# A change to a kernel

A Trainium2 kernel in Tile. Each change is traced through the code before it is run; then its result is given, and at the end why.

## The inputs

From the reference program:

~~~python
kernel_name = 'mk_adj_preln_d1_adj_256_d506c4'
def setup_inputs(seed: int = 0):
    np.random.seed(seed)
    _w = jnp.asarray
    def _rec_inputs():
        import jax
        import jax.numpy as jnp
        _gk = jax.random.key(seed)
        x = 7.22e-05 + 1 * jax.random.normal(jax.random.fold_in(_gk, 1), (32, 512, 256), jnp.float32)
        _a = jax.random.bernoulli(jax.random.fold_in(_gk, 2), 0.015625, (32, 512, 512))
        _a = jnp.logical_or(_a, jnp.swapaxes(_a, -1, -2))
        _a = jnp.logical_or(_a, jnp.eye(512, dtype=bool))
        _af = _a.astype(jnp.float32)
        adj = _af
        return x, adj
    x, adj = _rec_inputs()
    def _L0_gnn_setup():
        import jax, jax.numpy as jnp
        import numpy as np
        from jax import lax
        DIM = 256
        EPS = 1e-05
        def _bn(h, g, b, m, v):
            scale = g / jnp.sqrt(v + EPS)
            return h * scale[None, :, None] + (b - m * scale)[None, :, None]
        def _conv1d(h, w, pad):
            return lax.conv_general_dilated(h, w, window_strides=(1,), padding=[(pad, pad)], dimension_numbers=('NCH', 'OIH', 'NCH'))
        key = jax.random.key(seed)
        ks = jax.random.split(key, 16)
        bs, n, d = (16, 2048, DIM)
        s = 0.05
        return {'x': jax.random.normal(ks[0], (bs, n, d), jnp.float32), 'mask': jnp.ones((bs, n, n), jnp.float32), 'w_se': jax.random.normal(ks[1], (3, d), jnp.float32) * s, 'b_se': jnp.zeros((3,), jnp.float32), 'conv1_w': jax.random.normal(ks[2], (d, d, 1), jnp.float32) * s, 'bn1_g': jnp.ones((d,), jnp.float32), 'bn1_b': jnp.zeros((d,), jnp.float32), 'bn1_m': jnp.zeros((d,), jnp.float32), 'bn1_v': jnp.ones((d,), jnp.float32), 'conv2_w': jax.random.normal(ks[3], (d, d, 17), jnp.float32) * s, 'bn2_g': jnp.ones((d,), jnp.float32), 'bn2_b': jnp.zeros((d,), jnp.float32), 'bn2_m': jnp.zeros((d,), jnp.float32), 'bn2_v': jnp.ones((d,), jnp.float32), 'w_msg': jax.random.normal(ks[4], (d, d), jnp.float32) * s, 'b_msg': jnp.zeros((d,), jnp.float32), 'w_ih': jax.random.normal(ks[5], (3 * d, 2 * d), jnp.float32) * s, 'b_ih': jnp.zeros((3 * d,), jnp.float32), 'w_hh': jax.random.normal(ks[6], (3 * d, d), jnp.float32) * s, 'b_hh': jnp.zeros((3 * d,), jnp.float32)}
    _L0_gnn_all = _L0_gnn_setup()
    _L0_gnn_in = {k: v for k, v in _L0_gnn_all.items() if k in ('w_se', 'b_se', 'conv1_w', 'bn1_g', 'bn1_b', 'bn1_m', 'bn1_v', 'conv2_w', 'bn2_g', 'bn2_b', 'bn2_m', 'bn2_v', 'w_msg', 'b_msg', 'w_ih', 'b_ih', 'w_hh', 'b_hh', )}
    del _L0_gnn_all
    return {
        "x": x,
        "adj": adj,
        "L0_gnn_w_se": _L0_gnn_in["w_se"],
        "L0_gnn_b_se": _L0_gnn_in["b_se"],
        "L0_gnn_conv1_w": _L0_gnn_in["conv1_w"],
        "L0_gnn_bn1_g": _L0_gnn_in["bn1_g"],
        "L0_gnn_bn1_b": _L0_gnn_in["bn1_b"],
        "L0_gnn_bn1_m": _L0_gnn_in["bn1_m"],
        "L0_gnn_bn1_v": _L0_gnn_in["bn1_v"],
        "L0_gnn_conv2_w": _L0_gnn_in["conv2_w"],
        "L0_gnn_bn2_g": _L0_gnn_in["bn2_g"],
        "L0_gnn_bn2_b": _L0_gnn_in["bn2_b"],
        "L0_gnn_bn2_m": _L0_gnn_in["bn2_m"],
        "L0_gnn_bn2_v": _L0_gnn_in["bn2_v"],
        "L0_gnn_w_msg": _L0_gnn_in["w_msg"],
        "L0_gnn_b_msg": _L0_gnn_in["b_msg"],
        "L0_gnn_w_ih": _L0_gnn_in["w_ih"],
        "L0_gnn_b_ih": _L0_gnn_in["b_ih"],
        "L0_gnn_w_hh": _L0_gnn_in["w_hh"],
        "L0_gnn_b_hh": _L0_gnn_in["b_hh"],
    }
~~~

## The kernel

This version passes the check below. Parts that the changes do not touch are left out, as marked.

~~~python
from contextlib import ExitStack, contextmanager
from functools import partial
import numpy as np
import concourse.bass as bass
import concourse.tile as tile
from concourse import mybir
from concourse.masks import make_identity
from concourse._compat import with_exitstack
FP = mybir.dt.float32
AF = mybir.ActivationFunctionType
ALU = mybir.AluOpType
P = 128
LN_EPS = 1e-5
BN_EPS = 1e-5
VEC = ["b_ih", "b_hh", "bn1_g", "bn1_b", "bn1_m", "bn1_v", "bn2_g", "bn2_b", "bn2_m", "bn2_v"]
V = 64
L = 80
UNITS = L // 2
ROWS = 2 * UNITS
def dft_constants(taps, tokens):
    u = np.arange(L)[:, None]
    f = np.arange(1, UNITS)[None, :]
# ... lines 23 to 39 left out
    pieces, spans = [], []
    for r in range(0, len(rows), P):
        first, last = r // ROWS, (r + P - 1) // ROWS
        spans.append((max(0, first * V - taps // 2), min(tokens, last * V - taps // 2 + L)))
        pieces.append(rows[r : r + P, slice(*spans[-1])])
    groups = np.zeros((P, ROWS))
    for q in range(4):
# ... lines 47 to 64 left out
):
    nc = tc.nc
    B, N, D = x.shape
    KT = w2T.shape[1]
    PAD = KT // 2
    NS = w_seT.shape[1]
    DC = D // P
    NC = N // P
    G = 3 * D
    W = N // V
    GB = P // W
    NG = B // GB
    K3 = 3
    consts = ctx.enter_context(tc.tile_pool(name="consts", bufs=1))
    dram = ctx.enter_context(tc.tile_pool(name="dram", bufs=1, space=bass.MemoryType.DRAM))
    psum = ctx.enter_context(tc.tile_pool(name="psum", bufs=8, space=bass.MemoryType.PSUM))
    pools = {}
    outer = ExitStack()
    work = pools["work"] = outer.enter_context(tc.tile_pool(name="work", bufs=2, reuse_waits="tile"))
    early = outer.enter_context(tc.tile_pool(name="early", bufs=1, reuse_waits="tile"))
    wts = outer.enter_context(tc.tile_pool(name="wts", bufs=3, reuse_waits="tile"))
    def bank(name):
        return psum.tile([P, N], FP, tag="bank", name=name)
    X, ADJ, XN, HT, HQ, H1, MSG, A, NMP, ST, SL, SR = ({} for _ in range(12))
    XP, HP, NP, CP, YT, RZ, NT, OUT, AT, TS, MS = ({} for _ in range(11))
    def load_rows(dst, src, queue):
        for g in range(4):
            queue.dma_start(dst[32 * g : 32 * (g + 1)], src[64 * g : 64 * (g + 1)].rearrange("(e i) o -> i e o", e=DC))
    def load_x(b, queue=nc.sync):
        X[b] = pools["ahead" if b == GB else "first"].tile([P, NC, D], FP, tag="x", name=f"x_{b}", bufs=1 if b == GB else 3)
        queue.dma_start(X[b], x[b].rearrange("(c p) d -> p c d", p=P))
    ident = consts.tile([P, P], FP, name="ident")
    make_identity(nc, ident)
    minus_half = consts.tile([P, 8], FP, name="minus_half")
# ... lines 99 to 101 left out
    vec = consts.tile([P, ncol], FP, name="vec")
    nc.scalar.dma_start(vec, vecs)
    w1 = early.tile([P, DC, D], FP, name="w1")
    fwd = early.tile([P, 2 * L], FP, name="fwd")
    taps = early.tile([P, ROWS], FP, name="taps")
    back = consts.tile([P, back_np.shape[1]], FP, name="back")
    GC = G // P
    at, cols, n = {}, {}, 0
    for name in VEC:
        w = GC if name in ("b_ih", "b_hh") else DC
        cols[name] = slice(n, n + w)
        at[name] = vec[:, cols[name]]
        n += w
    brz = consts.tile([P, 2 * DC], FP, name="brz")
    vech = consts.tile([P, ncol], FP, name="vech")
    b_in, b_hn = (vech[:, cols[name]][:, 2 * DC :] for name in ("b_ih", "b_hh"))
    vec2 = early.tile([P, DC, ncol], FP, name="vec2")
    scale2, shift2 = (consts.tile([P, DC], FP, name=f"bn2_{k}") for k in ("scale", "shift"))
    def load_vectors():
        for g in range(4):
            c0 = 64 * (g % 2)
            nc.sync.dma_start(vec2[32 * g : 32 * (g + 1)], vecs[c0 : c0 + 64].rearrange("(e i) c -> i e c", e=DC))
    def vectors():
        for h in range(2):
            rows = slice(64 * h, 64 * (h + 1))
            nc.gpsimd.tensor_copy(vech[rows].rearrange("p (m e) -> p e m", e=DC),
                                  vec2[rows].rearrange("p e (m h) -> p e m h", h=2)[..., h])
        for name in VEC:
            at[name] = vech[:, cols[name]]
        nc.gpsimd.tensor_add(brz, at["b_ih"][:, : 2 * DC], at["b_hh"][:, : 2 * DC])
        batch_norm("bn2", scale2, shift2, nc.gpsimd)
    def batch_norm(k, scale, shift, engine):
        engine.tensor_scalar(scale, at[k + "_v"], BN_EPS, None, op0=ALU.add)
        nc.gpsimd.tensor_tensor(scale, scale, minus_half[:, :DC], op=ALU.pow)
        engine.tensor_mul(scale, scale, at[k + "_g"])
        engine.tensor_mul(shift, at[k + "_m"], scale)
        engine.tensor_sub(shift, at[k + "_b"], shift)
    def by_parity(t):
        return t.rearrange("p (q i) -> p i q", i=DC)
    scale1, shift1 = (consts.tile([P, DC], FP, name=f"bn1_{k}") for k in ("scale", "shift"))
    row1 = [bank(f"row1_{i}") for i in range(2)]
    shift1_row = early.tile([P, D], FP, name="shift1_row")
    def bn1_row(i, v, ones, diags):
        for c in range(DC):
            diag = diags[:, i, c, :]
            nc.scalar.activation(diag, ident, AF.Copy, scale=v[:, c : c + 1])
            nc.tensor.matmul(row1[i][:, c * P : (c + 1) * P], ones, diag, start=True, stop=True)
    def load_w1():
        t = W2P["w1"] = pools["gen"].tile([P, PI, D], FP, tag="w2p", name="w1_in", bufs=2)
        load_rows(t[:, :DC], w1T, nc.sync)
    def scale_w1():
        t = W2P.pop("w1")
        for c in range(DC):
            nc.vector.tensor_mul(w1[:, c, :].rearrange("p (i q) -> p i q", i=DC), by_parity(t[:, c, :]),
                                 by_parity(row1[0][:, :D]))
    def shift_w1():
        nc.scalar.copy(shift1_row.rearrange("p (i q) -> p i q", i=DC), by_parity(row1[1][:, :D]))
    wmsg = early.tile([P, DC, D + NS], FP, name="wmsg")
    bmsg = early.tile([P, D + NS], FP, name="bmsg")
    load_weights = [
        partial(nc.sync.dma_start, back, nc.inline_tensor(back_np, name="dft_back").ap()),
        partial(load_rows, wmsg[:, :, :D], w_msgT, nc.sync),
        partial(load_rows, wmsg[:, :, D:], w_seT, nc.sync),
        partial(nc.sync.dma_start, bmsg[:, :D], b_msg.to_broadcast([P, D])),
        partial(nc.sync.dma_start, bmsg[:, D:], b_se.rearrange("t o -> o t").to_broadcast([P, NS])),
        load_vectors,
        vectors,
    ]
    fl = early.tile([P, NC, 32], FP, name="fl")
    fr = early.tile([P, NC, 4, 32], FP, name="fr")
# ... lines 172 to 175 left out
    WD = dram.tile([ROWS, D * D + 4 * D], FP, name="wd")
    YD = [dram.tile([P, ROWS, D], FP, name=f"yd_{g}") for g in range(NG)]
    HD = [dram.tile([P, DC, N], FP, name=f"hd_{b}") for b in range(B)]
    ND = [dram.tile([P, DC, N], FP, name=f"nd_{b}") for b in range(B)]
    WS = [dram.tile([P, 7, 3, P], FP, name=f"ws_{k}") for k in range(K3)]
    QI = D // 4
    PI = 8
    SI = 4
    W2P, WST, STATS = {}, {}, {}
    def load_taps(gen, pc, queue=nc.gpsimd):
        t = W2P[pc] = gen.tile([P, PI, D], FP, tag="w2p", name=f"w2p_{pc}", bufs=2)
        src = w2T.rearrange("(q i) k o -> q k i o", q=4)[:, :, PI * pc : PI * (pc + 1)]
        for q in range(4):
            queue.dma_start(t[32 * q : 32 * q + 16], src[q, 0:16])
        queue.dma_start(t[16::32], src[:, 16])
    def weights_to_freq(gen, pc, i):
        per = N // D
        s = i % SI
        if s == 0:
            for q in range(4):
                WST[q] = gen.tile([ROWS, SI, D], FP, tag="wst", name=f"wst_{pc}_{i}_{q}", bufs=8)
        ps = []
        for q in range(4):
            p = bank(f"pw_{pc}_{i}_{q}")
            nc.tensor.matmul(p[:ROWS, :], taps[32 * q : 32 * q + KT, :],
                             W2P[pc][32 * q : 32 * q + KT, i : i + per, :], start=True, stop=True)
            ps.append(p)
        for q in range(4):
            dst = WST[q][:, s : s + per, :]
            src = ps[q][:ROWS, :].rearrange("r (i d) -> r i d", d=D)
            if (pc or i >= SI) and (q == 3 or (q == 1 and s == 0)):
                nc.vector.tensor_copy(dst, src)
            else:
                nc.scalar.copy(dst, src)
        if s + per == SI:
# ... lines 211 to 213 left out
    def halves(t):
        return t.rearrange("p (g e i) -> p e g i", g=4, e=DC)
    def by_half(t):
        return t.rearrange("p (e g i) -> p e g i", g=4, e=DC)
    def statistics(b):
        stats = work.tile([P, NC, 6], FP, tag="stats", name=f"stats_{b}")
        mv = work.tile([P, NC, 2], FP, tag="mv", name=f"mv_{b}")
        for c in range(NC):
            nc.vector.bn_stats(stats[:, c, :], X[b][:, c, :])
        for c in range(NC):
            nc.vector.bn_aggr(mv[:, c, :], stats[:, c, :])
        rstd = work.tile([P, NC], FP, tag="rstd", name=f"rstd_{b}")
        STATS[b] = mv, rstd
        nc.vector.tensor_scalar(rstd, mv[:, :, 1], LN_EPS, None, op0=ALU.add)
        nc.gpsimd.tensor_tensor(rstd, rstd, minus_half[:, :NC], op=ALU.pow)
    def normalise(b, by_scalar=False):
        mv, rstd = STATS.pop(b)
        XN[b] = pools["first"].tile([P, NC, D], FP, tag="xn", name=f"xn_{b}", bufs=2)
        if by_scalar:
            shift = work.tile([P, NC], FP, tag="shift", name=f"shift_{b}")
            nc.vector.scalar_tensor_tensor(shift, mv[:, :, 0], -1.0, rstd, op0=ALU.mult, op1=ALU.mult)
        for c in range(NC):
            dst, src = by_half(XN[b][:, c, :]), halves(X[b][:, c, :])
            if by_scalar:
                nc.scalar.activation(dst, src, AF.Identity, bias=shift[:, c : c + 1], scale=rstd[:, c : c + 1])
            else:
                nc.vector.tensor_scalar(dst, src, mv[:, c, 0:1], rstd[:, c : c + 1], op0=ALU.subtract, op1=ALU.mult)
        del X[b]
    def transpose_h(b):
        HT[b] = work.tile([P, DC, N], FP, tag="hT", name=f"hT_{b}")
        for dc in range(DC):
            p = bank(f"phT_{b}_{dc}")
            for c in range(NC):
                nc.tensor.transpose(p[:, c * P : (c + 1) * P], XN[b][:, c, dc * P : (dc + 1) * P], ident)
            if b == 0 and dc > 0:
                nc.scalar.activation(HT[b][:, dc, :], p, AF.Relu)
            else:
                nc.vector.tensor_scalar(HT[b][:, dc, :], p, 0.0, None, op0=ALU.max)
        nc.sync.dma_start(HD[b], HT[b])
        del XN[b]
    def conv1(b):
        H1[b] = pools["first"].tile([P, NC, D], FP, tag="h1", name=f"h1_{b}", bufs=2)
# ... lines 256 to 266 left out
        if b % GB != GB - 1:
            del HT[b]
    def windows_to_freq(b, xf):
        w0 = (b % GB) * W
        per = 2
        for ic in range(DC):
            for c0 in range(0, NC, per):
# ... lines 274 to 277 left out
                w = w0 + 2 * c0
                nc.scalar.copy(xf[:, ic, :, w : w + 2 * per],
                               p[:, : per * 2 * L].rearrange("p (w f) -> p f w", f=L))
        del H1[b]
    WT, WSUM, BOTH = {}, {}, {}
    def load_unit(g, u, pool=wts):
        t = WT[g, u] = pool.tile([P, 2, DC, D], FP, tag="wt", name=f"wt_{g}_{u}")
        for k in range(2):
            nc.sync.dma_start(t[:, k], WD[2 * u + k, : D * D].rearrange("(p i o) -> p i o", i=DC, o=D))
    def sum_unit(pw, g, u):
        t = WSUM[g, u] = pw.tile([P, DC, D], FP, tag="wsum", name=f"wsum_{g}_{u}", bufs=2)
        nc.gpsimd.tensor_tensor(t, WT[g, u][:, 0], WT[g, u][:, 1], op=ALU.add)
    def factors_of(xf, u):
        return xf[:, :, 2 * u, :], xf[:, :, 2 * u + 1, :]
    def prepare(pw, g, u, xf):
        if (g, u) not in WT:
            load_unit(g, u)
        if u > 0:
            if (g, u) not in WSUM:
                sum_unit(pw, g, u)
            re, im = factors_of(xf, u)
            both = BOTH[g, u] = pw.tile([P, DC, P], FP, tag="both", name=f"both_{g}_{u}", bufs=2)
            nc.gpsimd.tensor_tensor(both, re, im, op=ALU.add)
    def product(pw, g, u, xf, later=None):
        if u > 0 and (g, u) not in BOTH or (g, u) not in WT:
            prepare(pw, g, u, xf)
        wt = WT.pop((g, u))
        re, im = factors_of(xf, u)
        wr, wi = wt[:, 0], wt[:, 1]
        y = pw.tile([P, 2, D], FP, tag="y", name=f"y_{g}_{u}", bufs=3)
        p = bank(f"py_{g}_{u}")
        k1, k2 = p[:, :D], p[:, D:]
        if u == 0:
            terms = [(k1, re, wr), (k2, im, wi)]
        else:
            both, wsum = BOTH.pop((g, u)), WSUM.pop((g, u))
            k3 = bank(f"py2_{g}_{u}")[:, :D]
# ... lines 315 to 319 left out
        if u == 0:
            nc.scalar.copy(y_re, halves(k1))
            nc.scalar.copy(y_im, halves(k2))
        else:
            nc.scalar.copy(y_re, halves(k1))
            nc.scalar.mul(y_im, halves(k1), -2.0)
            nc.vector.tensor_sub(y_re, y_re, halves(k2))
            nc.vector.tensor_add(y_im, y_im, halves(k3))
        store = partial(nc.scalar.dma_start, YD[g][:, 2 * u : 2 * u + 2, :], y)
        if later is None:
            store()
        else:
            later.append(store)
    def load_adj(b):
        ADJ[b] = pools["nodes"].tile([P, N // 32, P], FP, tag="adj", name=f"adj_{b}", bufs=2)
        rows = adj[b].rearrange("(j r) (g m) -> g r j m", r=32, g=4)
        for g in range(4):
            nc.sync.dma_start(ADJ[b][32 * g : 32 * (g + 1)], rows[g])
    def load_h(b):
        HT[b] = work.tile([P, DC, N], FP, tag="hT", name=f"hT2_{b}")
        nc.sync.dma_start(HT[b], HD[b])
    def by_chunk(t):
        return t.rearrange("p (g c k) -> p c g k", g=4, c=NC)
    def chunks(t):
        return t.rearrange("p (c g k) -> p c g k", g=4, c=NC)
    def by_chunks(b):
        HQ[b] = work.tile([P, DC, N], FP, tag="hq", name=f"hq_{b}", bufs=2)
        for ic in range(DC):
            nc.scalar.copy(chunks(HQ[b][:, ic, :]), by_chunk(HT[b][:, ic, :]))
        del HT[b]
    def message(b, halves=range(2)):
        if 0 in halves:
            MSG[b] = pools["nodes"].tile([P, NC, D], FP, tag="msg", name=f"msg_{b}", bufs=3)
            ST[b] = pools["nodes"].tile([P, 2, NC, NS], FP, tag="st", name=f"st_{b}", bufs=2)
        hq = HQ[b]
        h = NC // 2
        for c0 in (h * k for k in halves):
            m = MSG[b][:, c0 : c0 + h, :]
            for j in range(h):
                c = c0 + j
                p = bank(f"pm_{b}_{c}")
                for ic in range(DC):
                    nc.tensor.matmul(p[:, : D + NS], hq[:, ic, c * P : (c + 1) * P], wmsg[:, ic, :],
                                     start=(ic == 0), stop=(ic == DC - 1))
                nc.vector.tensor_add(ST[b][:, 0, c, :], p[:, D : D + NS], bmsg[:, D:])
                nc.vector.tensor_add(m[:, j, :], p[:, :D], bmsg[:, :D])
            nc.scalar.activation(m, m, AF.Relu)
        if 1 in halves:
            del HQ[b]
    def features(b):
        st = ST.pop(b)
        nc.vector.tensor_mul(st[:, 1], st[:, 0], st[:, 0])
        s1, s2 = (st[:, k, :, None, :].to_broadcast([P, NC, 4, NS]) for k in range(2))
        nc.vector.tensor_copy(fl[:, :, :NS], st[:, 0])
        nc.vector.tensor_copy(fl[:, :, NS : 2 * NS], st[:, 1])
        nc.vector.tensor_scalar(fr[:, :, :, :NS], s1, 2.0, None, op0=ALU.mult)
        nc.vector.tensor_scalar(fr[:, :, :, 2 * NS : 3 * NS], s2, -1.0, None, op0=ALU.mult)
    def factors(b):
        p = bank(f"psl_{b}")
        nc.tensor.transpose(p[:, :P], fl.rearrange("p c k -> p (c k)"), ident)
        t = SL[b] = pools["nodes"].tile([P, P], FP, tag="sl", name=f"sl_{b}", bufs=2)
        nc.scalar.copy(t, p[:, :P])
        p = bank(f"psr_{b}")
        for c in range(NC):
            nc.tensor.transpose(p[:, c * P : (c + 1) * P], fr[:, c].rearrange("p g k -> p (g k)"), ident)
        t = SR[b] = pools["nodes"].tile([P, N], FP, tag="sr", name=f"sr_{b}", bufs=2)
        nc.scalar.copy(by_chunk(t), chunks(p))
    def turn(b, mcs):
        for mc in mcs:
            at = AT[b, mc] = pools["nodes"].tile([P, N], FP, tag="at", name=f"at_{b}_{mc}", bufs=2)
            nc.vector.transpose(at.rearrange("p (j k) -> p j k", k=32), ADJ[b][:, :, 32 * mc : 32 * (mc + 1)])
        if NC - 1 in mcs:
            del ADJ[b]
    def exponents(b):
        A[b] = pools["nodes"].tile([P, NC, N], FP, tag="A", name=f"A_{b}", bufs=2)
        sl, sr = SL.pop(b), SR.pop(b)
        pd = [bank(f"pd_{b}_{mc}") for mc in range(NC)]
        for mc in range(NC):
            rows = slice(32 * mc, 32 * mc + 3 * NS)
            nc.tensor.matmul(pd[mc], sl[rows, :], sr[rows, :], start=True, stop=True)
        for mc in range(NC):
            nc.scalar.activation(A[b][:, mc, :], pd[mc], AF.Exp)
    def masked(b, mcs):
        for mc in mcs:
            nc.vector.tensor_mul(A[b][:, mc, :], A[b][:, mc, :], AT.pop((b, mc)))
    H = N // 2
    def quads(t, width):
        return [t[:, 2 * k : 2 * k + 2, width * j : width * (j + 1)] for k in range(2) for j in range(2)]
    def affinity_sums(b):
        b11, b12, b21, b22 = quads(A[b], H)
        t = TS[b] = pools["nodes"].tile([P, 3, 2, H], FP, tag="ts", name=f"ts_{b}", bufs=1)
        sub = ALU.subtract
        nc.gpsimd.tensor_tensor(t[:, 0], b22, b12, op=sub)
        nc.gpsimd.tensor_tensor(b12, b12, b11, op=sub)
        nc.gpsimd.tensor_tensor(t[:, 1], b22, b12, op=sub)
        nc.gpsimd.tensor_tensor(t[:, 2], b21, t[:, 1], op=sub)
    def message_sums(b):
        a11, a21, a12, a22 = quads(MSG[b], P)
        t = MS[b] = pools["nodes"].tile([P, 3, 2, P], FP, tag="ms", name=f"ms_{b}", bufs=1)
        sub = ALU.subtract
        nc.gpsimd.tensor_tensor(t[:, 0], a11, a21, op=sub)
        nc.gpsimd.tensor_tensor(a21, a21, a22, op=ALU.add)
        nc.gpsimd.tensor_tensor(t[:, 1], a21, a11, op=sub)
        nc.gpsimd.tensor_tensor(t[:, 2], a12, t[:, 1], op=sub)
    def aggregate(b):
        NMP[b] = work.tile([P, DC, N], FP, tag="nmp", name=f"nmp_{b}", bufs=1)
        for dc in range(DC):
            p = bank(f"pn_{b}_{dc}")
            for mc in range(NC):
                nc.tensor.matmul(p, MSG[b][:, mc, dc * P : (dc + 1) * P], A[b][:, mc, :],
                                 start=(mc == 0), stop=(mc == NC - 1))
            nc.scalar.copy(NMP[b][:, dc, :], p)
        del MSG[b], A[b]
    def aggregate7(b):
        m11, s1, m12, m22 = quads(MSG.pop(b), P)
        b11, t1, b21, b22 = quads(A.pop(b), H)
        (s3, s2, s4), (t3, t2, t4) = ([t[:, n] for n in range(3)] for t in (MS.pop(b), TS.pop(b)))
        nmp = NMP[b] = work.tile([P, DC, N], FP, tag="nmp", name=f"nmp_{b}", bufs=1)
        c11, c12, c21, c22 = (nmp[:, i, H * j : H * (j + 1)] for i in range(2) for j in range(2))
        p1 = pools["nodes"].tile([P, H], FP, tag="p7", name=f"p7_{b}", bufs=2)
        def add_product(bk, left, right, first):
            for k in range(2):
                nc.tensor.matmul(bk, left[:, k, :], right[:, k, :], start=(first and k == 0), stop=(k == 1),
                                 skip_group_check=True)
        x, y, z = (bank(f"pn{k}_{b}")[:, :H] for k in range(3))
        add_product(x, m11, b11, True)
        nc.scalar.copy(p1, x)
        add_product(y, s2, t2, True)
        nc.scalar.copy(c12, y)
        add_product(z, s1, t1, True)
        nc.scalar.copy(c21, z)
        add_product(x, m12, b21, False)
        nc.scalar.copy(c11, x)
        add_product(y, s3, t3, False)
        nc.scalar.copy(c22, y)
        nc.vector.tensor_add(c12, c12, p1)
        nc.vector.tensor_add(c22, c22, p1)
        nc.vector.tensor_add(c22, c22, c21)
        add_product(z, s4, b22, False)
        nc.vector.tensor_add(c12, c12, z)
        add_product(y, m22, t4, False)
        nc.vector.tensor_add(c21, p1, y)
    def save_nmp(b):
        nc.scalar.dma_start(ND[b], NMP.pop(b))
    Q1, Q6, Q2, Q7, Q5, Q4, Q3 = range(7)
    B11, B12, B21, B22 = range(4)
    def combine_weights():
        steps = []
        for k, src in enumerate((w_hhT, w_ihT[D:], w_ihT[:D])):
            w, t = (pools["sums"].tile([P, n, 3 * P], FP, tag=f"w{n}", name=f"w{n}_{k}", bufs=m) for n, m in ((4, 1), (7, 2)))
            rows = w.rearrange("p (c h) m -> p c (h m)", c=DC)
            load = (partial(nc.sync.dma_start, rows, src.rearrange("(c p) m -> p c m", p=P)) if k == 1 else
                    partial(load_rows, rows, src, nc.sync))
            if k == 0:
                steps.append([])
            steps[-1].append(load)
            if k > 0:
                steps.append([])
            a11, a21, a12, a22 = (
                w[:, 2 * c : 2 * c + 2].rearrange("p h m -> p (h m)").rearrange("p (g i o) -> p g i o", i=2, o=32)[:, :, i]
                for c in range(DC) for i in range(2)
            )
            q = [t[:, n].rearrange("p (g o) -> p g o", o=32) for n in range(7)]
            for (dst, x1, x2, op), kept in zip(
                ((Q5, a21, a22, ALU.add), (Q6, q[Q5], a11, ALU.subtract),
                 (Q7, a11, a21, ALU.subtract), (Q3, a12, q[Q6], ALU.subtract)),
                ((Q1, a11), (Q2, a12), (Q4, a22), None),
            ):
                steps.append([partial(nc.gpsimd.tensor_tensor, q[dst], x1, x2, op=op)])
                if kept:
                    steps[-1].append(partial(nc.scalar.copy, q[kept[0]], kept[1]))
            steps[-1].append(partial(nc.sync.dma_start, WS[k], t.rearrange("p q (g o) -> p q g o", o=P)))
        return steps
    def load_combined(sw, q0, q1):
        for k in range(K3):
            nc.gpsimd.dma_start(sw[:, k, q0:q1], WS[k][:, q0:q1])
    def load_pair(p, queue=nc.sync):
        YT[p] = [pools["ops"].tile([P, len(spans), D], FP, tag="yt", name=f"yt_{p}_{j}", bufs=4) for j in range(2)]
        HP[p] = pools["ops"].tile([P, 8, N], FP, tag="hp", name=f"hp_{p}")
        NP[p] = pools["ops"].tile([P, 7, N], FP, tag="np", name=f"np_{p}")
        for j in range(2):
            b = 2 * p + j
            queue.dma_start(HP[p][:, j:4:2], HD[b])
            g, w0 = b // GB, (b % GB) * W
            rows = YD[g][w0 : w0 + W].rearrange("w r d -> (w r) d")
            queue.dma_start(YT[p][j], rows.rearrange("(c p) d -> p c d", p=P))
        for j in range(2):
            queue.dma_start(NP[p][:, j:4:2], ND[2 * p + j])
    def load_pair_x(p):
        XP[p] = []
        for b in (2 * p, 2 * p + 1):
            t = pools["work"].tile([P, N // 32, D // 4], FP, tag="x", name=f"xb_{b}", bufs=3)
            for g in range(4):
                nc.sync.dma_start(t[32 * g : 32 * (g + 1)], quarter(x[b], g))
            XP[p].append(t)
    def quarter(src, g):
        return src[:, 64 * g : 64 * (g + 1)].rearrange("(j t) d -> t j d", t=32)
    def operands(t, keep):
        t3 = 7 if keep else B12
        return [t[:, i, :] for i in (B11, 5, B21, t3, 4, 6, B22)]
    def sums(t, keep):
        t3 = 7 if keep else B12
        sub = ALU.subtract
        for dst, a, b in ((4, B12, B11), (5, B22, 4), (6, B21, 5), (t3, B22, B12)):
            nc.gpsimd.tensor_tensor(t[:, dst, :], t[:, a, :], t[:, b, :], op=sub)
    def inverse(p):
        CP[p] = pools["ops"].tile([P, 7, N], FP, tag="cp", name=f"cp_{p}")
        for j in range(2):
            for oc in range(DC):
                bk = bank(f"pc2_{2 * p + j}_{oc}")
                n = 0
                for c, (t0, t1) in enumerate(spans):
                    nc.tensor.matmul(bk[:, t0:t1], YT[p][j][:, c, oc * P : (oc + 1) * P], back[:, n : n + t1 - t0],
                                     start=(c == 0), stop=(c == len(spans) - 1), skip_group_check=True)
                    n += t1 - t0
                xc = CP[p][:, 2 * oc + j, :]
                nc.vector.scalar_tensor_tensor(xc, bk, scale2[:, oc : oc + 1], HP[p][:, 2 * oc + j, :],
                                               op0=ALU.mult, op1=ALU.add)
                nc.scalar.activation(xc, xc, AF.Relu, bias=shift2[:, oc : oc + 1], scale=1.0)
        del YT[p]
    def into(bk, q, o, ks, terms, first, t=slice(0, N)):
        for i, k in enumerate(ks):
            nc.tensor.matmul(bk[:, t], sw[:, k, q, o, :], terms[k][q][:, t], start=(first and i == 0), stop=(i == len(ks) - 1),
                             skip_group_check=True)
    def temp(role, name):
        return pools["late"].tile([P, N], FP, tag=role, name=f"{role}_{name}", bufs=2)
    def gates_rz(p, terms, between, outs=range(2)):
        if 0 in outs:
            RZ[p] = pools["late"].tile([P, 2 * DC, 2, N], FP, tag="rz", name=f"rz_{p}", bufs=1)
# ... lines 549 to 551 left out
        def sigmoid(src, o, i, j):
            g = 2 * o + i
            nc.scalar.activation(rz[:, g, j, :], src, AF.Sigmoid, bias=brz[:, g : g + 1], scale=1.0)
        def result(bk, other, o, i, j):
            dst = rz[:, 2 * o + i, j, :]
            nc.vector.tensor_add(dst, other, bk)
            sigmoid(dst, o, i, j)
# ... lines 559 to 587 left out
    def last_z(p, terms):
        d, o, ks = RZ[p], 1, range(K3)
        def gated(src, other, i, j, t=slice(0, N)):
            z, g = d[:, DC + i, j, t], DC + i
            if other is not None:
                nc.vector.tensor_add(z, other[:, t], src[:, t])
                src = z
            nc.scalar.activation(z, src, AF.Sigmoid, bias=brz[:, g : g + 1], scale=1.0)
        def places(i, t):
            return slice(t.start // 32, t.stop // 32), slice(32 * i, 32 * (i + 1))
        def turned(i, j, t=slice(0, N)):
            dst, (js, half) = d[:, i, j, t], places(i, t)
            nc.vector.tensor_mul(dst, dst, d[:, DC + i, j, t])
            if (p, j) not in OUT:
                OUT[p, j] = pools["late"].tile([P, N // 32, D // 4], FP, tag="o", name=f"o_{p}_{j}", bufs=2)
            nc.vector.transpose(OUT[p, j][:, js, half], dst.rearrange("p (j k) -> p j k", k=32))
        def added(i, j, t=slice(0, N)):
            js, half = places(i, t)
            x = XP[p][j][:, js, half]
            nc.vector.tensor_add(x, x, OUT[p, j][:, js, half])
# ... lines 608 to 643 left out
    def gate_n(p, terms, last):
        rz, o = RZ[p], 2
        NT[p] = nt = pools["late"].tile([P, DC, 2, N], FP, tag="nt", name=f"nt_{p}", bufs=2)
        h, i_ = [0], [1, 2]
        add, mul = ALU.add, ALU.mult
        def pair(q, banks, first):
            for bk, ks in zip(banks, (h, i_)):
                into(bk, q, o, ks, terms, first)
        def scaled(bk, other, other_i, i, j):
            n = nt[:, i, j, :]
            if other is None:
                nc.vector.scalar_tensor_tensor(n, bk, b_hn[:, i : i + 1], rz[:, i, j, :], op0=add, op1=mul)
            else:
                nc.vector.scalar_tensor_tensor(n, bk, b_hn[:, i : i + 1], other, op0=add, op1=add)
                nc.vector.tensor_mul(n, n, rz[:, i, j, :])
                nc.vector.tensor_add(n, n, other_i)
        def closing(bk, i, j):
            n = nt[:, i, j, :]
            nc.vector.tensor_add(n, n, bk)
            nc.scalar.activation(n, n, AF.Tanh, bias=b_in[:, i : i + 1], scale=1.0)
# ... lines 664 to 690 left out
        for i, j in ((0, 0), (1, 1), (1, 0), (0, 1)):
            (nc.gpsimd if last else nc.vector).tensor_tensor(rz[:, i, j, :], HP[p][:, 2 * i + j, :], nt[:, i, j, :],
                                                             op=ALU.subtract)
            if last and j == 0:
                early_out(p, i, j)
            elif not last:
                blend(p, i, j, nc.gpsimd if p == B // 2 - 2 and i != j else nc.vector)
    def early_out(p, i, j):
        if (i, j) == (0, 0):
            OUT[p] = pools["work"].tile([P, N // 32, D // 4], FP, tag="x", name=f"on_{p}", bufs=3)
        OUT[p, j] = OUT[p]
        to_tokens(p, j, i)
        o = OUT.pop((p, j))
        if i != j:
            (nc.gpsimd if j else nc.vector).tensor_tensor(XP[p][j], XP[p][j], o, op=ALU.add)
    def blend(p, i, j, engine):
        n, d = NT[p][:, i, j, :], RZ[p][:, i, j, :]
        engine.tensor_tensor(d, d, RZ[p][:, DC + i, j, :], op=ALU.mult)
        engine.tensor_tensor(n, n, d, op=ALU.add)
    def to_tokens(p, j, dc, src=None):
        if (p, j) not in OUT:
            OUT[p, j] = pools["late"].tile([P, N // 32, D // 4], FP, tag="o", name=f"o_{p}_{j}", bufs=2)
        nc.vector.transpose(OUT[p, j][:, :, 32 * dc : 32 * (dc + 1)], (NT[p][:, dc, j, :] if src is None else src).rearrange("p (j k) -> p j k", k=32))
    def finish(p, j):
        for dc in range(DC):
            to_tokens(p, j, dc)
        nc.vector.tensor_add(XP[p][j], XP[p][j], OUT.pop((p, j)))
        store(p, j, [nc.sync])
    def store(p, j, queues, t=slice(0, N)):
        js = slice(t.start // 32, t.stop // 32)
        for g in range(4):
            queues[g % len(queues)].dma_start(quarter(out[2 * p + j], g)[:, js], XP[p][j][32 * g : 32 * (g + 1), js])
    def spread(todo, i, n):
        return todo[len(todo) * i // n : len(todo) * (i + 1) // n]
    def first_part(g, freq, between, left=()):
        b0, b1 = g * GB, (g + 1) * GB
        for b in range(b0, b0 + 3):
            if b not in X and (g == 0 or b == b0):
                load_x(b)
        if g == 0:
            t = XN[b0] = pools["first"].tile([P, NC, D], FP, tag="xn", name="rows", bufs=2)
# ... lines 732 to 737 left out
            bn1_row(1, shift1, ones, diags)
        if b0 not in STATS:
            statistics(b0)
        normalise(b0)
# ... lines 742 to 745 left out
        def fill():
            for step in left.pop(0) if left else ():
                step()
        if g > 0:
# ... lines 750 to 759 left out
        for b in range(b0, b1):
            if b + 3 < b1:
                load_x(b + 3, nc.sync if b < 3 else nc.gpsimd)
            if b == b0:
                conv1(b)
                one, two = between(0) if g == 0 else ([], [])
                for step in one:
                    step()
                fill()
                if g == 0:
                    transpose_h(b + 1)
                    statistics(b + 2)
                    normalise(b + 2)
                else:
                    normalise(b + 2)
                    transpose_h(b + 1)
                fill()
                xf, last_two = freq(g), two
                continue
            if g == 0:
                slots = last_two if b == b0 + 1 else between(b - b0)
                def slot():
                    for step in slots.pop(0) if slots else ():
                        step()
                if b == b0 + 1:
# ... lines 785 to 790 left out
                    load_h(b0)
                if b + 2 < b1:
                    statistics(b + 2)
                if b + 1 < b1:
                    transpose_h(b + 1)
                if b > b0 + 2:
                    slot()
                if b + 2 < b1:
                    normalise(b + 2)
                if b > b0 + 1:
                    conv1(b)
                    slot()
                if b == b1 - 1:
                    by_chunks(b)
                    load_h(b0 + 1)
                windows_to_freq(b - 1, xf)
                slot()
                continue
            if b + 2 < b1:
                statistics(b + 2)
            if b + 1 < b1:
                transpose_h(b + 1)
            if b + 2 < b1:
                normalise(b + 2)
            one, two = between(b - b0)
            conv1(b)
            if b == b1 - 1:
                load_h(b0)
            for step in one:
                step()
            windows_to_freq(b - 1, xf)
            for step in two:
                step()
        if g > 0:
            by_chunks(b1 - 1)
            load_h(b0 + 1)
        windows_to_freq(b1 - 1, xf)
        by_chunks(b0)
        return xf
    @contextmanager
    def phase(*names, bufs=1):
        with ExitStack() as stack:
            for name in names:
                pools[name] = stack.enter_context(tc.tile_pool(name=name, bufs=bufs, reuse_waits="tile"))
            yield
    with tc.tile_pool(name="freq", bufs=1) as fpool:
        def freq_tile(g):
            return fpool.tile([P, DC, L, P], FP, tag="xf", name=f"xf_{g}")
        with phase("first", "gen"):
            gen = pools["gen"]
            per = N // D
            steps = [partial(weights_to_freq, gen, pc, i) for pc in range(QI // PI) for i in range(0, PI, per)]
            X[0] = pools["first"].tile([P, NC, D], FP, tag="x", name="x_0", bufs=3)
            for c in range(NC):
                (nc.sync if c % 2 == 0 else nc.scalar).dma_start(X[0][:, c, :], x[0, c * P : (c + 1) * P, :])
            load_w1()
            load_x(1)
            load_taps(gen, 0, nc.sync)
            nc.scalar.dma_start(taps, nc.inline_tensor(taps_np, name="dft_taps").ap())
            nc.scalar.dma_start(fwd, nc.inline_tensor(fwd_np, name="dft_fwd").ap())
            def between(b):
                if 1 <= b <= len(load_weights):
                    load_weights[b - 1]()
                n = (2, 0, *(3 if b in (6, 11) else 2 for b in range(2, GB)))[b]
                mine = [[steps.pop(0)] for _ in range(n)]
                if b % 2 == 0 and b // 2 + 1 < QI // PI:
                    mine[b > 0].insert(0, partial(load_taps, gen, b // 2 + 1))
                return (mine[0], mine[1:]) if b == 0 else mine
            with tc.manual_schedule():
                xf = first_part(0, freq_tile, between)
                for u in range(2):
                    load_unit(0, u)
        LEFT = 4
        def nodes(g, xf, units, last, following=()):
            b1 = (g + 1) * GB
            pw = pools["pw"]
            todo = [b1 - 1] + list(range(g * GB, b1 - 1))
            loads = [u for u in (*units, *following) if (g, u) not in WT]
            stores = []
            def load_units(n):
                for _ in range(n):
                    if loads:
                        load_unit(g, loads.pop(0))
            def flush():
                while stores:
                    stores.pop(0)()
            def multiply(u):
                product(pw, g, u, xf, stores)
                if u + 2 in units:
                    prepare(pw, g, u + 2, xf)
                load_units(1)
            load_adj(todo[0])
            load_adj(todo[1])
            load_units(3 - sum((g, u) in WT for u in units))
            load_h(todo[3])
            message(todo[0])
            features(todo[0])
            message(todo[1], [0])
            factors(todo[0])
            message(todo[1], [1])
            turn(todo[0], [0, 1])
            features(todo[1])
            exponents(todo[0])
            by_chunks(todo[2])
            masked(todo[0], [0, 1])
            turn(todo[0], [2, 3])
            masked(todo[0], [2, 3])
            affinity_sums(todo[0])
            prepare(pw, g, units[1], xf)
            for i, b in enumerate(todo):
                mine = spread(units, i, last) if i < last else []
                more = todo[i + 1 : i + 5]
                seven = i <= last
                if g + 1 < NG and i == GB // 2:
                    load_x(b1)
                if g + 1 < NG and i == 3 * GB // 4:
                    statistics(b1)
                if len(more) > 1:
                    load_adj(more[1])
                if len(more) > 3:
                    load_h(more[3])
                if seven:
                    message_sums(b)
                if more:
                    factors(more[0])
                flush()
                for u in mine[:1]:
                    multiply(u)
                if len(more) > 1:
                    message(more[1])
                    flush()
                    features(more[1])
                if more:
                    turn(more[0], [0, 1])
                    exponents(more[0])
                    masked(more[0], [0, 1])
                for u in mine[1:2]:
                    multiply(u)
                if more:
                    turn(more[0], [2, 3])
                    masked(more[0], [2, 3])
                if seven:
                    aggregate7(b)
                else:
                    aggregate(b)
                if more and i + 1 <= last:
                    affinity_sums(more[0])
                flush()
                for u in mine[2:]:
                    multiply(u)
                save_nmp(b)
                if len(more) > 2:
                    by_chunks(more[2])
            flush()
        with phase("pw", "ahead"):
            with phase("nodes"):
                with tc.manual_schedule():
                    nodes(0, xf, range(UNITS - LEFT), GB, range(UNITS - LEFT, UNITS - LEFT + 2))
            with phase("first", "sums"):
                combine = combine_weights()
                def between(b):
                    if b == GB - 3:
                        for u in range(3):
                            load_unit(1, u)
                    two = [partial(sum_unit, pools["pw"], 1, b - GB + 3)] if b > GB - 3 else []
                    return combine[b - 1] if 0 < b <= len(combine) else [], two
                pw, (u0, u1, u2, u3) = pools["pw"], range(UNITS - LEFT, UNITS)
                left = [[partial(load_unit, 0, u2, pools["sums"])],
                        [partial(prepare, pw, 0, u1, xf), partial(product, pw, 0, u0, xf), partial(prepare, pw, 0, u2, xf)],
                        [partial(product, pw, 0, u1, xf), partial(load_unit, 0, u3)],
                        [partial(prepare, pw, 0, u3, xf), partial(product, pw, 0, u2, xf)],
                        [partial(product, pw, 0, u3, xf)]]
                prepare(pw, 0, u0, xf)
                with tc.manual_schedule():
                    xf = first_part(1, freq_tile, between, left)
            with phase("nodes"):
                with tc.manual_schedule():
                    nodes(1, xf, range(UNITS), GB - 3)
    outer.close()
    with phase("late"), phase("sw"), phase("ops", bufs=2), phase("work"), tc.manual_schedule():
        pairs = B // 2
        sw = pools["sw"].tile([P, K3, 7, 3, P], FP, name="sw")
        load_pair(0, nc.gpsimd)
        load_combined(sw, 0, 2)
        sums(HP[0], True)
        sums(NP[0], False)
        load_combined(sw, 2, 7)
        inverse(0)
        sums(CP[0], False)
        for p in range(pairs):
            more = p + 1 < pairs
            if more:
                load_pair(p + 1)
            terms = [operands(HP[p], True), operands(NP[p], False), operands(CP[p], False)]
            def between(i):
                if p > 0:
                    finish(p - 1, i)
                if i == 1:
                    load_pair_x(p)
                    if more:
                        sums(HP[p + 1], True)
                        sums(NP[p + 1], False)
            if more:
                gates_rz(p, terms, between)
                inverse(p + 1)
                sums(CP[p + 1], False)
                gate_n(p, terms, False)
            else:
                gates_rz(p, terms, between, [0])
                gate_n(p, terms, True)
                last_z(p, terms)
def kernel(**inputs):
    import numpy as _np
    import concourse.bacc as _bacc
    import concourse.tile as _tile
    from concourse import mybir as _mybir
    from concourse.bass_utils import run_bass_kernel_spmd as _run
    a = {name.removeprefix("L0_gnn_"): _np.asarray(v) for name, v in inputs.items()}
    arrays = {
        "x": a["x"],
        "adj": a["adj"],
        "vecs": _np.concatenate([a[name].reshape(-1, P) for name in VEC]).T,
        "w_seT": a["w_se"].T,
# ... lines 1014 to 1023 left out
    args = [
        nc.dram_tensor(f"in_{name}_dram", v.shape, _mybir.dt.from_np(v.dtype), kind="ExternalInput").ap()
        for name, v in arrays.items()
    ]
    args.append(
        nc.dram_tensor("out_dram", arrays["x"].shape, _mybir.dt.from_np(arrays["x"].dtype), kind="ExternalOutput").ap()
# ... lines 1030 to 1035 left out
~~~

## The check

Each version is built for the chip and then run in the instruction-level simulator with its race detector on. The run must end, and the outputs must be finite and agree with the reference within bounds. A version can fail by a data race, a semaphore race, a deadlock, NaN or inf, wrong values, a read of memory that it has not written, or a refusal by the build. The simulator fills memory that was never written with NaN and refuses most reads of bytes that still belong to an earlier tile. Tile gives a tile its slot at its first write; tiles of one tag take their slots in the order in which the code first writes them, while other ready work may be reordered; a deadlock over slots is found when the kernel is built. The race detector takes semaphore waits and drains, with what follows from them, as order. Queue order serves between TensorE's matmuls and transposes, except in the row-tile case below; on another engine it does not order a compute instruction's write after an earlier compute instruction's read, whatever the distance. It also counts as data races, when nothing orders them, two engines on one PSUM bank and 32-partition quadrant, reads included; two matmuls from different row tiles of one tiling mode into one bank and quadrant; and two Pool instructions in which different Q7 cores both read or both write the same 16 partitions, the cores being counted from each operand's start partition. A wait on an engine's compute instruction covers its earlier compute instructions. Most reads of SBUF or PSUM bytes last written under another tensor's name are refused, padding included.

## Change 1, to the kernel above

~~~diff
--- before.py
+++ after.py
@@ -421,15 +421,17 @@
         nc.gpsimd.tensor_tensor(a21, a21, a22, op=ALU.add)
         nc.gpsimd.tensor_tensor(t[:, 1], a21, a11, op=sub)
         nc.gpsimd.tensor_tensor(t[:, 2], a12, t[:, 1], op=sub)
-    def aggregate(b):
-        NMP[b] = work.tile([P, DC, N], FP, tag="nmp", name=f"nmp_{b}", bufs=1)
-        for dc in range(DC):
+    def aggregate(b, dcs=range(2)):
+        if 0 in dcs:
+            NMP[b] = work.tile([P, DC, N], FP, tag="nmp", name=f"nmp_{b}", bufs=1)
+        for dc in dcs:
             p = bank(f"pn_{b}_{dc}")
             for mc in range(NC):
                 nc.tensor.matmul(p, MSG[b][:, mc, dc * P : (dc + 1) * P], A[b][:, mc, :],
                                  start=(mc == 0), stop=(mc == NC - 1))
             nc.scalar.copy(NMP[b][:, dc, :], p)
-        del MSG[b], A[b]
+        if DC - 1 in dcs:
+            del MSG[b], A[b]
     def aggregate7(b):
         m11, s1, m12, m22 = quads(MSG.pop(b), P)
         b11, t1, b21, b22 = quads(A.pop(b), H)
@@ -858,8 +860,6 @@
                 return (mine[0], mine[1:]) if b == 0 else mine
             with tc.manual_schedule():
                 xf = first_part(0, freq_tile, between)
-                for u in range(2):
-                    load_unit(0, u)
         LEFT = 4
         def nodes(g, xf, units, last, following=()):
             b1 = (g + 1) * GB
@@ -880,27 +880,32 @@
                     prepare(pw, g, u + 2, xf)
                 load_units(1)
             load_adj(todo[0])
+            load_units(3 - sum((g, u) in WT for u in units))
             load_adj(todo[1])
-            load_units(3 - sum((g, u) in WT for u in units))
             load_h(todo[3])
             message(todo[0])
             features(todo[0])
+            message_sums(todo[0])
             message(todo[1], [0])
             factors(todo[0])
             message(todo[1], [1])
-            turn(todo[0], [0, 1])
             features(todo[1])
             exponents(todo[0])
             by_chunks(todo[2])
+            turn(todo[0], [0, 1])
             masked(todo[0], [0, 1])
             turn(todo[0], [2, 3])
             masked(todo[0], [2, 3])
+            prepare(pw, g, units[1], xf)
             affinity_sums(todo[0])
-            prepare(pw, g, units[1], xf)
             for i, b in enumerate(todo):
                 mine = spread(units, i, last) if i < last else []
                 more = todo[i + 1 : i + 5]
                 seven = i <= last
+                def bring():
+                    if len(more) > 1:
+                        message(more[1])
+                        features(more[1])
                 if g + 1 < NG and i == GB // 2:
                     load_x(b1)
                 if g + 1 < NG and i == 3 * GB // 4:
@@ -909,22 +914,24 @@
                     load_adj(more[1])
                 if len(more) > 3:
                     load_h(more[3])
-                if seven:
-                    message_sums(b)
                 if more:
                     factors(more[0])
                 flush()
+                if i == 0:
+                    bring()
                 for u in mine[:1]:
                     multiply(u)
-                if len(more) > 1:
-                    message(more[1])
-                    flush()
-                    features(more[1])
+                if i > 0:
+                    bring()
+                if not seven:
+                    aggregate(b, [0])
                 if more:
                     turn(more[0], [0, 1])
                     exponents(more[0])
+                    if len(more) > 2:
+                        by_chunks(more[2])
                     masked(more[0], [0, 1])
-                for u in mine[1:2]:
+                for u in mine[1:2] if more else mine[1:]:
                     multiply(u)
                 if more:
                     turn(more[0], [2, 3])
@@ -932,15 +939,14 @@
                 if seven:
                     aggregate7(b)
                 else:
-                    aggregate(b)
+                    aggregate(b, [1])
+                stores.append(partial(save_nmp, b))
                 if more and i + 1 <= last:
+                    message_sums(more[0])
                     affinity_sums(more[0])
-                flush()
-                for u in mine[2:]:
-                    multiply(u)
-                save_nmp(b)
-                if len(more) > 2:
-                    by_chunks(more[2])
+                if more:
+                    for u in mine[2:]:
+                        multiply(u)
             flush()
         with phase("pw", "ahead"):
             with phase("nodes"):
~~~

### Trace

1. Hunks in order.
 - `aggregate` gains `dcs`; it touches tag `nmp` (1 buffer), banks `pn_*`, and the deletion of `MSG[b]`, `A[b]`.
 - The two `load_unit(0, u)` calls after `first_part(0, ...)` go (tag `wt`, 3 buffers).
 - The `nodes` prologue: `load_units` moves before the second `load_adj`; `message_sums(todo[0])` is added; `turn` moves after `by_chunks`; `prepare` moves before `affinity_sums` (tags `wt`, `adj`, `ms`, `at`, `both`, `wsum`).
 - `bring()` is new. It runs before the first product at i = 0 and after it otherwise, and contains no `flush()`.
 - `message_sums(b)` at the top of the trip goes; `message_sums(more[0])` comes after the aggregation.
 - `aggregate` is split around `turn`/`exponents`; `by_chunks(more[2])` moves up.
 - `save_nmp` becomes a deferred entry of `stores`; the late `flush()` is removed; `mine[2:]` runs only with `more`, and otherwise `mine[1:]` runs earlier (tag `y`, 3 buffers).

2. Sizes: D = 256, N = 512, B = 32, DC = 2, NC = 4, W = 512/64 = 8, GB = 16, NG = 2, UNITS = 40. Group 0 calls `nodes(0, xf, range(36), 16, ...)`; group 1 calls `nodes(1, xf, range(40), 13)`.

3. `aggregate`. It runs only when `seven = i <= last` is false: never in group 0, and for i = 14 and 15 in group 1. `[0]` allocates and fills half 0; `[1]` fills half 1 and then deletes, since DC - 1 = 1. Does a second `nmp` tile find its single slot? The previous `save_nmp` sits in `stores`, and the next trip's `flush()` precedes `aggregate(b, [0])` and also `aggregate7(b)`. The final `flush()` covers the last. `partial(save_nmp, b)` pops `NMP` only when called, and the key is still there. This closes.

4. Weight units. In group 0, `3 - sum(...)` is now 3 - 0, so units 0, 1, 2 fill the three `wt` slots. `multiply(0)` pops unit 0, prepares unit 2 and loads unit 3 into the slot of unit 0, whose readers are already issued. In group 1, `load_unit(1, u)` for u = 0..2 has run in `between`, so the count is 0. At the end of group 0 units 36 and 37 stay loaded, as `following` asks. `WSUM` and `BOTH` hold at most two entries: prepare(1), product(0), prepare(2), product(1), prepare(3). This closes.

5. Sums. `message_sums(todo[0])` reads `MSG[todo[0]]`, both halves of which `message(todo[0])` has written, the Relu included. Afterwards `message_sums(more[0])` is guarded by `i + 1 <= last`, which is `seven` of the next trip. Its one `ms` slot is last read by `aggregate7(b)`, which is written before it. `ts` follows the same pattern. For group 1, i = 13 has i + 1 = 14 > 13, so trips 14 and 15 get unmodified messages and affinities, as plain `aggregate` needs. The operands remain SBUF tiles, so Pool touches no PSUM.

6. Message pipeline. `message(more[1])` on trip i needs `HQ[todo[i+2]]`. For i = 0 the prologue makes `by_chunks(todo[2])`; afterwards trip i - 1 makes `by_chunks(more[2])` = todo[i+2]. On trip i `by_chunks(todo[i+3])` comes after `bring()`, so at most two `hq` tiles are live. `load_h(todo[i+4])` finds `hT` holding only todo[i+3]. `msg` holds todo[i], todo[i+1] and todo[i+2], three of three; todo[i-1] was last read by the previous aggregation. `features(more[1])` overwrites `fl` and `fr` after `factors(more[0])` has read them. `bring` is called in the trip that defines it, so its `more` is the right one.

7. Adjacency. `turn` fills two `at` tiles, `masked` consumes both, then the next two are made; two slots suffice. `load_adj(more[1])` replaces `adj` of todo[i], whose last `turn` ran one trip earlier. This closes.

8. Product outputs. `product` allocates `y = pw.tile(..., tag="y", ..., bufs=3)`; the printed copies write it on ScalarE; and `store = partial(nc.scalar.dma_start, YD[g][...], y)` goes to `later.append(store)`. So in `nodes` a `y` slot is released only by a DMA that is issued at a later `flush()`, also on the ScalarE queue. How many `y` tiles gather between flushes? After the change the loop body has one `flush()`, before `mine[:1]`. So every unit of one trip gathers.

9. Group 0: `spread(range(36), i, 16)` runs from 36i//16 to 36(i+1)//16. i = 0 gives 0..1 (two), i = 3 gives 6..8 (three), i = 15 gives 33..35 (three, by `mine[:1]` and then `mine[1:]`). The maximum is three, matching three slots exactly, and the next trip flushes before its first product. Group 0 closes without a spare slot.

10. Group 1: boundaries 40i//13 are 0, 3, 6, 9, 12, 15, 18, 21, 24, 27, 30, 33, 36, 40. Trips 0 to 11 have three units. Trip 12 runs from 480//13 = 36 to 40, which is units 36, 37, 38, 39: four.

11. Trip 12 by hand. `more = todo[13:17]` has three entries, so the `more` branch holds. `flush()` empties `stores`. `mine[:1]` makes y_1_36; `bring()` no longer flushes; `mine[1:2]` makes y_1_37; `aggregate7(b)` runs; `stores.append(partial(save_nmp, b))` only appends; `mine[2:]` makes y_1_38 and then y_1_39. Slots: 36, 37 and 38 occupy all three. The first write of y_1_39 needs the slot of y_1_36, whose store lies in `stores` until the `flush()` of trip 13.

12. Could that store be taken earlier? It is traced after the copies of y_1_39, on the same engine, ScalarE, and the group is inside `tc.manual_schedule()`, which as named keeps the written order. Then ScalarE waits at the copy into y_1_39 for a DMA that stands behind it in its own stream. The old code ran `flush()` inside the message block and again before `mine[2:]`, so at that point at most two tiles were pending: 38 and 39. Both of those flushes are removed. If other ready work might overtake the blocked copy, the store could be pulled forward; inside a manual schedule this is unlikely.

13. Remaining place: banks. `aggregate(b, [0])` takes one bank before `exponents` takes four; the copy and the four Exp activations that evacuate them are written after their matmuls, so the eight slots rotate. The left-out lines of `product` (between allocating `k3` and the copies) carry the matmuls and the views `y_re`, `y_im`; the count of `y` tiles does not depend on them.

14. Weighing. Buffers for messages, affinities, weights and `nmp` all close. One fault remains: four deferred `y` tiles on trip 12 of group 1 against three slots, with the releasing store behind the waiting write on ScalarE. It would be met when the kernel is built, before any value is computed. The forecast is a slot deadlock; the doubt is only whether the manual schedule strictly keeps the written order.

Verdict before the run: it deadlocks (chance of passing: 9 in 100).

### Result

The version deadlocked.

~~~text
DeadlockException: Deadlock detected!
Tile y_1_39_8059 (needed by I-8068, InstTensorCopy from kernel.py::324) is waiting for a slot of tag 'y' of pool 'pw' (bufs=3); all of that tag's slots are held by y_1_36_7913, y_1_37_7984, y_1_38_8046.
If the tiles on a line above must be live at the same time, raise bufs= for their tag or give some of them another tag.
  line 1037, in kernel: with _tile.TileContext(nc) as tc:
~~~

## Trying a fix

Steps 10 to 12 found this: in trip 12 of group 1 `y_1_39` wants a slot while `y_1_36`, `y_1_37` and `y_1_38` fill the three. A repair must issue the pending stores before the fourth product; no other trip has more than three units.

~~~diff
--- before.py
+++ after.py
@@ -946,5 +946,7 @@
                     affinity_sums(more[0])
                 if more:
-                    for u in mine[2:]:
+                    for n, u in enumerate(mine[2:]):
+                        if n > 0:
+                            flush()
                         multiply(u)
             flush()
~~~

Before unit 39 the flush issues the stores of 36, 37 and 38 and the save of `NMP`, which `aggregate7(b)` has filled, so the copy into `y_1_39` waits only for a DMA already ahead of it. Trips of three units keep their order. The deadlock hid trips 13 to 15 and every race and value check. By recount the single `nmp` slot, two `A` slots and three `msg` slots suffice there, so a pass is likely. Chance of passing: 88 in 100.

The patched version passed the check.

The run confirms that the early flush removes the deadlock and that nothing behind it fails; it was not run on a chip. The patch cures the fault, giving up the deferral of four queued entries in trip 12. Raising `bufs=3` of tag `y` was not run. "must issue the pending stores" is too strong: unit 36's suffices. "waits only for a DMA" is false: the copy reads `halves(k1)`, so it also waits for matmuls.

## Why change 1 failed

The deciding rule comes from the code: a `y` slot is reused only after its store has read it, and `later.append(store)` only queues that DMA until a `flush()`. A ScalarE write must not need a slot whose release stands behind it in ScalarE's own stream. Before the change, `flush()` after `message(more[1])` and another before `mine[2:]` kept at most two tiles pending when trip 12 ended.

On a chip. The build stops while the instructions are being ordered, so no program exists and nothing reaches a chip.

The trace in hindsight. The forecast was right, and steps 8, 10 and 11 decided it. Recounted, group 0 peaks at three units per trip, as step 9 says. Step 12 guessed from its name that `tc.manual_schedule()` keeps the written order; the deadlock settles that no store was pulled ahead here. Step 13 rested partly on the left-out lines of `product`, which do not affect the count. No second fault was named, and the patched version passed, so the check found none behind the first.

To carry over. When a change removes or moves the calls that issue deferred stores, count the most tiles of each tag made between two such calls, taking the uneven last trip of an integer split, and compare it with that tag's `bufs`.
